# A change to a kernel

A Trainium2 kernel in raw Bass. Each change is traced through the code before it is run; then its result is given, and at the end why.

## The inputs

From the reference program:

~~~python
kernel_name = 'mk_adj_preln_d4_adj_r2_86c03c'
~~~

The reference program's inputs, by name, type and shape:

~~~text
x: float32 [4096, 64]
adj: float32 [4096, 4096]
L0_gnn_t: float32 [1]
L1_gnn_weight: float32 [64, 64]
L2_gnn_W: float32 [64, 64]
L2_gnn_b: float32 [64]
L3_gnn_W_gat: float32 [64, 64]
L3_gnn_a_gat: float32 [128, 1]
L3_gnn_w_ih_e: float32 [192, 128]
L3_gnn_w_hh_e: float32 [192, 64]
L3_gnn_b_ih_e: float32 [192]
L3_gnn_b_hh_e: float32 [192]
L3_gnn_w_ih_n: float32 [192, 64]
L3_gnn_w_hh_n: float32 [192, 64]
L3_gnn_b_ih_n: float32 [192]
L3_gnn_b_hh_n: float32 [192]
~~~

## The kernel

This version passes the check below.

~~~python
from contextlib import ExitStack
import numpy as np
import concourse.bass as bass
from concourse import mybir
F32 = mybir.dt.float32
F32R = mybir.dt.float32r
BF16 = mybir.dt.bfloat16
ALU = mybir.AluOpType
ACT = mybir.ActivationFunctionType
AX_X = mybir.AxisListType.X
P = 128
EPS = 1e-5
F_CONST, B_CONST, R_CONST = 1.0, 0.1, 0.01
ALPHA = 0.2
NEG_INF = -9000000000000000.0
ABSENT = -3.0e38
def gnn_stack(nc, x, adj, bd1, w2s, b2, wgat_t2, a2, wih_n_t, b_in, we1, we2, haug, out):
    N, D = x.shape
    RT = N // P
    IT = 4
    BLK = IT * P
    NB = N // BLK
    NQ = 4
    QC = N // NQ
    NT = N // P
    NS = NT // 2
    SQ = NS // NQ
    G3 = 3 * D
    EV = G3 + 2
    GT = 4
    NG = NT // GT
    NSLOT = 4
    turned_dram = nc.dram_tensor("turned_adj", (NB, NG, P, GT * BLK), F32, kind="Internal").ap()
    turned_chunks = turned_dram.rearrange("b (q g) p n -> b q p g n", q=NQ)
    adj_blocks = adj.rearrange("(b t p) j -> b p t j", t=IT, p=P)
    x_rows = x.rearrange("(t p) d -> p t d", p=P)
    out_rows = out.rearrange("(b t p) d -> b p t d", t=IT, p=P)
    with ExitStack() as ctx:
        def sb(name, shape, dt=F32):
            return ctx.enter_context(nc.sbuf_tensor(name, shape, dt))
        def sem(name):
            return ctx.enter_context(nc.semaphore(name))
        PS = ctx.enter_context(nc.psum_tensor("PS", [P, 8, 512], F32))
        TURN, ACC_A, ACC_P, ACC_M, ACC_N, TAIL, TAIL2 = 0, 2, 3, 4, 5, 6, 7
        G4 = PS[:, 4:8, :]
        U4 = PS[:, 0:2, 0:2 * G3].rearrange("p b (h g) -> p b h g", h=2)
        G1, U1 = PS[:, 6:7, :], PS[:, 0, :]
        WIDE = 1
        nat = sb("nat", [P, NQ, IT, QC])
        chunk = nat[:].rearrange("p q t (k n) -> p q (t k) n", n=BLK)
        spill = sb("spill", [P, NSLOT * GT * BLK])
        groups = spill[:].rearrange("p (g k n) -> p g k n", g=NSLOT, k=GT)
        H3T = spill[0:D, 0:N]
        low = spill[:, N:N + 4 * BLK].rearrange("p (k n) -> p k n", k=4)
        own = spill[:, N + 4 * BLK:N + 8 * BLK].rearrange("p (k n) -> p k n", k=4)
        pos = sb("pos", [P, 8, BLK], F32R)
        neg = sb("neg", [P, 4, BLK], F32R)
        X = sb("X", [P, RT, D])
        H_buf = sb("H_buf", [P, RT * 2 * D])
        H01 = H_buf[:].rearrange("p (t d) -> p t d", t=RT)
        H3 = H_buf[:, 0:RT * D].rearrange("p (t d) -> p t d", t=RT)
        RH, PN, NN, OO = (H_buf[:, RT * D + k * 2 * IT * D:RT * D + (k + 1) * 2 * IT * D]
                          .rearrange("p (k t d) -> p k t d", k=2, t=IT) for k in range(4))
        H2 = sb("H2", [P, RT, D])
        H3HL = sb("H3HL", [P, RT, 2 * D], F32R)
        hT = sb("hT", [D + 2, BLK])
        saved = sb("saved", [P, 4, BLK])
        diag_sq = sb("diag_sq", [P, IT, P])
        ident = sb("ident", [P, P])
        ones = sb("ones", [P, D])
        dN = sb("dN", [P, RT])
        b2_sb = sb("b2_sb", [P, D])
        b_in_sb = sb("b_in_sb", [P, D])
        bd1_sb = sb("bd1_sb", [P, 2 * D])
        w2s_sb = sb("w2s_sb", [P, D])
        wg_sb = sb("wg_sb", [D, 2 * D])
        a2_sb = sb("a2_sb", [D, 2])
        wn_sb = sb("wn_sb", [D, G3])
        we1_sb = sb("we1_sb", [P, EV])
        we2_sb = sb("we2_sb", [P, EV])
        haug_sb = sb("haug_sb", [D + 2, 512])
        v2_sb = sb("v2_sb", [P, G3])
        eps_sb = sb("eps_sb", [P, 1])
        LG = 8
        xc = sb("xc", [P, LG, D])
        sq = sb("sq", [P, LG, D])
        st = sb("st", [P, 5, LG])
        hrow = sb("hrow", [P, IT, D])
        wrow = sb("wrow", [P, IT, D])
        sgn_blk = sb("sgn_blk", [P, IT, NQ])
        pos_blk = sb("pos_blk", [P, IT, NQ])
        sgn_n = sb("sgn_n", [P, RT])
        pos_n = sb("pos_n", [P, RT])
        junk_a = sb("junk_a", [P, QC], BF16)
        junk_v = sb("junk_v", [P, QC], BF16)
        dsign = sb("dsign", [P, 2, RT])
        cnt = sb("cnt", [P, RT, 3])
        pen = sb("pen", [P, RT, 2])
        below_p = sb("below_p", [P, 1])
        any_below = sb("any_below", [1, 1], mybir.dt.int32)
        V = sb("V", [P, IT, 3])
        E = sb("E", [P, IT, 3])
        sm = sb("sm", [P, 4, IT])
        row_term = sb("row_term", [P, 2, IT])
        pr = sb("pr", [P, IT, 2])
        T1 = sb("T1", [P, IT, G3])
        TH = sb("TH", [P, 2, IT, 2 * D])
        x_loaded = [sem(f"x_loaded{i}") for i in range(RT // LG)]
        bd1_loaded = sem("bd1_loaded")
        w_loaded = sem("w_loaded")
        nat_loaded = [sem(f"nat_loaded{i}") for i in range(NQ)]
        ident_made = sem("ident_made")
        consts_made = sem("consts_made")
        prod_made = sem("prod_made")
        prod_saved = sem("prod_saved")
        turned = sem("turned")
        spilled = [sem(f"spilled{i}") for i in range(NSLOT)]
        step_used = sem("step_used")
        even_out = sem("even_out")
        odd_out = sem("odd_out")
        signs_done = sem("signs_done")
        above_done = sem("above_done")
        counts_taken = sem("counts_taken")
        masked = sem("masked")
        acc_full = sem("acc_full")
        acc_saved = sem("acc_saved")
        sums_a = sem("sums_a")
        var_ready = sem("var_ready")
        std_ready = sem("std_ready")
        h_ready = sem("h_ready")
        tail_ready = sem("tail_ready")
        rows_ready = sem("rows_ready")
        hT_made = sem("hT_made")
        hT_saved = sem("hT_saved")
        hT_block = sem("hT_block")
        diag_made = sem("diag_made")
        diag_wide = sem("diag_wide")
        v_ready = sem("v_ready")
        e_ready = sem("e_ready")
        p_ready = sem("p_ready")
        t_ready = sem("t_ready")
        g_ready = sem("g_ready")
        r_ready = sem("r_ready")
        pn_ready = sem("pn_ready")
        n_ready = sem("n_ready")
        out_ready = sem("out_ready")
        stored = sem("stored")
        below_counted = sem("below_counted")
        below_summed = sem("below_summed")
        any_below_ready = sem("any_below_ready")
        block = ctx.enter_context(nc.Block())
        def over_blocks(eng, body, last_apart):
            body(0, True, False)
            with eng.Fori(1, NB - 1 if last_apart else NB) as b:
                body(b, False, False)
            if last_apart:
                body(NB - 1, False, True)
        def either_way(eng, pass3):
            eng.wait_ge(any_below_ready, 1)
            some = eng.value_load(any_below[0:1, 0:1], min_val=0, max_val=1)
            with eng.If(some != 0):
                pass3(True)
            with eng.Else():
                pass3(False)
        def sums_saved(b, below):
            return 2 * NB + b * (4 if below else 2)
        def group_free(eng, b, g):
            if not (isinstance(b, int) and b == 0 and g < NSLOT):
                eng.wait_ge(spilled[g % NSLOT], 16 * (b * (NG // NSLOT) + g // NSLOT))
        def all_spilled(eng):
            for k in range(NSLOT):
                eng.wait_ge(spilled[k], 16 * (NG // NSLOT) * NB)
        @block.sync
        def _(sp):
            for g in range(RT // LG):
                sp.dma_start(X[:, g * LG:(g + 1) * LG, :], x_rows[:, g * LG:(g + 1) * LG, :]).then_inc(x_loaded[g], 16)
            sp.dma_start(bd1_sb[:], bd1).then_inc(bd1_loaded, 16)
            def load_adj(b, q):
                sp.dma_start(nat[:, q, :, :], adj_blocks[b, :, :, q * QC:(q + 1) * QC]).then_inc(nat_loaded[q], 16)
            def spill_group(b, g):
                sp.wait_ge(even_out, b * NS + (g + 1) * GT // 2)
                sp.wait_ge(odd_out, b * NS + (g + 1) * GT // 2)
                sp.dma_start(turned_dram[b, g], spill[:, (g % NSLOT) * GT * BLK:(g % NSLOT + 1) * GT * BLK])\
                  .then_inc(spilled[g % NSLOT], 16)
            def load_turned(b, q):
                sp.dma_start(chunk[:, q, :, :].rearrange("p (g k) n -> p g (k n)", k=GT),
                             turned_chunks[b, q]).then_inc(nat_loaded[q], 16)
            for q in range(NQ):
                load_adj(0, q)
            with sp.Fori(1, NB) as b:
                for q in range(NQ):
                    spill_group(b - 1, 2 * q)
                    spill_group(b - 1, 2 * q + 1)
                    sp.wait_ge(turned, (b - 1) * NT + (q + 1) * 2 * SQ + 4)
                    load_adj(b, q)
            for g in range(NG):
                spill_group(NB - 1, g)
            for k in range(NSLOT):
                sp.wait_ge(spilled[k], 16 * (NG // NSLOT) * (NB - 1))
            sp.wait_ge(turned, NB * NT)
            sp.wait_ge(signs_done, NB * NQ * IT)
            sp.wait_ge(above_done, NB * NQ * IT)
            for q in range(NQ):
                load_turned(0, q)
            all_spilled(sp)
            for p in (1, 2):
                if p == 2:
                    for q in range(NQ):
                        sp.wait_ge(step_used, (NB - 1) * NS + (q + 1) * SQ)
                        load_turned(0, q)
                with sp.Fori(1, NB) as b:
                    for q in range(NQ):
                        sp.wait_ge(step_used, ((p - 1) * NB + b - 1) * NS + (q + 1) * SQ)
                        load_turned(b, q)
        @block.gpsimd
        def _(pool):
            nc.gpsimd.memset(ident[:], 0.0)
            pool.drain()
            nc.gpsimd.affine_select(out=ident[:], in_=ident[:], compare_op=ALU.not_equal, fill=1.0, base=0,
                                    pattern=[[-1, P]], channel_multiplier=1).then_inc(ident_made, 1)
            with nc.allow_non_contiguous_dma(reason="the diagonal"):
                loads = [(w2s_sb, w2s), (wg_sb, wgat_t2), (a2_sb, a2), (wn_sb, wih_n_t),
                         (we1_sb, we1), (we2_sb, we2), (haug_sb, haug),
                         (b2_sb, b2.to_broadcast([P, D])), (b_in_sb, b_in.to_broadcast([P, D]))]
                for dst, src in loads:
                    pool.dma_start(dst[:, 0:src.shape[1]], src).then_inc(w_loaded, 16)
                diag = bass.AP(tensor=adj.tensor, offset=adj.offset, ap=[[N + 1, P], [P * (N + 1), RT], [1, 1]])
                pool.dma_start(dN[:].rearrange("p (t o) -> p t o", o=1), diag).then_inc(w_loaded, 16)
            with pool.Fori(0, NB) as b:
                pool.wait_ge(out_ready, b * IT + IT)
                pool.dma_start(out_rows[b], X[:, bass.ds(b * IT, IT), :]).then_inc(stored, 16)
            pool.wait_ge(stored, 16 * NB)
        N_LOADS = 10
        @block.tensor
        def _(pe):
            def turn(b, s):
                if s % SQ == 0:
                    pe.wait_ge(nat_loaded[(s // SQ) % NQ], 16 * (b + s // NS + 1))
                for c in (2 * s, 2 * s + 1):
                    q, k = (c // (2 * SQ)) % NQ, c % (2 * SQ)
                    for it in range(IT):
                        ins = pe.transpose(PS[:, TURN + c % 2, it * P:(it + 1) * P],
                                           nat[:, q, it, k * P:(k + 1) * P], ident[:])
                    ins.then_inc(turned, 1)
            def products(p, b, s, below):
                cs = (2 * s, 2 * s + 1)
                for c in cs:
                    A = groups[:, (c // GT) % NSLOT, c % GT, :] if p == 0 else chunk[:, c // (2 * SQ), c % (2 * SQ), :]
                    if p == 0:
                        ins = pe.matmul(PS[:, ACC_A, :], H01[:, c, :], A, start=c == 0, stop=c == NT - 1)
                    else:
                        half = slice(D * (c % 2), D * (c % 2) + D)
                        ins = pe.matmul(PS[half, ACC_A, :], (H2, H3)[p - 1][:, c, :], A, start=c < 2, stop=c >= NT - 2)
                if p == 2:
                    if s == NS - 1:
                        ins.then_inc(sums_a, 1)
                    for c in cs if below else ():
                        half = slice(D * (c % 2), D * (c % 2) + D)
                        pe.matmul(PS[half, ACC_N, :], H3[:, c, :], low[:, c % 4, :], start=c < 2, stop=c >= NT - 2)
                    if s == 0 and not (isinstance(b, int) and b == 0):
                        pe.wait_ge(acc_saved, sums_saved(b, below))
                    for c in cs:
                        ins = pe.matmul(PS[:, ACC_P, :], H3HL[:, c, :], pos[:, c % 8, :], start=c == 0, stop=c == NT - 1)
                    for c in cs if below else ():
                        ins = pe.matmul(PS[:, ACC_M, :], H3HL[:, c, :], neg[:, c % 4, :], start=c == 0, stop=c == NT - 1)
                if p > 0:
                    ins.then_inc(step_used, 1)
                elif s == NS - 1:
                    ins.then_inc(acc_full, 1)
            def tail12(p, b):
                pe.wait_ge(acc_saved, p * NB + b + 1)
                for it in range(IT):
                    rows = saved[:, 0, it * P:(it + 1) * P]
                    w, n = ((bd1_sb, 2 * D), (w2s_sb, D))[p]
                    ins = pe.matmul(PS[:, TAIL, it * n:(it + 1) * n], rows, w[:], start=True, stop=True)
                ins.then_inc(tail_ready, 1)
            def turn_h3(b):
                for it in range(IT):
                    ins = pe.transpose(PS[0:D, TAIL2, it * P:(it + 1) * P], hrow[:, it, :], ident[:])
                ins.then_inc(hT_made, 1)
            def tail3(b, it, below):
                cols = slice(it * P, (it + 1) * P)
                if it == 0:
                    pe.wait_ge(acc_saved, sums_saved(b + 1, below))
                    pe.wait_ge(hT_block, b + 1)
                elif below:
                    pe.wait_ge(pn_ready, b * IT + it)
                G = G1[:, 0, :] if below else G4[:, it, :]
                U = U1[:, 0:G3] if below else U4[:, it // 2, it % 2, :]
                pe.matmul(G, hT[:, cols], haug_sb[:], start=True, stop=False, skip_group_check=True)
                pe.matmul(G[:, D:D + EV], saved[:, 1, cols], we1_sb[:], start=False, stop=not below, skip_group_check=True)
                if below:
                    pe.matmul(G[:, D:D + EV], saved[:, 2, cols], we2_sb[:], start=False, stop=True, skip_group_check=True)
                    pe.matmul(U1[:, G3:2 * G3], saved[:, 3, cols], v2_sb[:], start=True, stop=True)
                ins = pe.matmul(U, saved[:, 0, cols], v2_sb[:], start=True, stop=True)
                if below or it == IT - 1:
                    ins.then_inc(tail_ready, 1)
            def widen_diag(b, below):
                pe.wait_ge(diag_made, b + 1)
                if not below and not (isinstance(b, int) and b == 0):
                    pe.wait_ge(t_ready, b)
                pe.matmul(PS[0:D, WIDE, :], ones[:], diag_sq[:].rearrange("p t q -> p (t q)"),
                          start=True, stop=True).then_inc(diag_wide, 1)
            def pass_block(p, below=False):
                def body(b, first, last):
                    for s in range(NS):
                        if p == 0:
                            pe.wait_ge(even_out, b * NS + s + 1)
                            pe.wait_ge(odd_out, b * NS + s + 1)
                            if not (last and s == NS - 1):
                                turn(b, s + 1)
                        elif s % SQ == 0:
                            pe.wait_ge(nat_loaded[s // SQ], 16 * (p * NB + b + 1))
                        if s == 0 and not first:
                            pe.wait_ge(acc_saved, p * NB + b if p < 2 else sums_saved(b - 1, below) + (2 if below else 1))
                        if first and p == 0 and (2 * s) % LG == 0:
                            pe.wait_ge(h_ready, 2 * s // LG + 1)
                        if first and p > 0 and s == 0:
                            pe.wait_ge(rows_ready, p * NB)
                        if p == 2:
                            pe.wait_ge(masked, b * NS + s + 1)
                        if not first and p == 1 and s == 8:
                            pe.wait_ge(rows_ready, NB + b)
                        products(p, b, s, below)
                        if not first and p < 2 and s == 2:
                            tail12(p, b - 1)
                        if not first and p == 1 and s == 8:
                            turn_h3(b - 1)
                        if not first and p == 2 and s in ((1, 4, 7, 10) if below else (1, 2, 3, 4)):
                            tail3(b - 1, (s - 1) // (3 if below else 1), below)
                        if p == 2 and s == 11:
                            widen_diag(b, below)
                return body
            pe.wait_ge(ident_made, 1)
            pe.wait_ge(consts_made, 1)
            turn(0, 0)
            pe.wait_ge(bd1_loaded, 16)
            over_blocks(pe, pass_block(0), True)
            pe.wait_ge(w_loaded, 16 * N_LOADS)
            pe.matmul(PS[:, TAIL2, 0:2], wg_sb[:], a2_sb[:], start=True, stop=True)
            pe.matmul(PS[:, TAIL2, 2:2 + G3], wg_sb[:], wn_sb[:], start=True, stop=True).then_inc(prod_made, 1)
            tail12(0, NB - 1)
            pe.wait_ge(below_counted, 1)
            pe.matmul(PS[0:1, TAIL2, 0:1], below_p[:], ones[:, 0:1], start=True, stop=True).then_inc(below_summed, 1)
            over_blocks(pe, pass_block(1), False)
            tail12(1, NB - 1)
            pe.wait_ge(rows_ready, 2 * NB)
            turn_h3(NB - 1)
            pe.wait_ge(hT_saved, NB)
            def pass3(below):
                over_blocks(pe, pass_block(2, below), False)
                for it in range(IT):
                    tail3(NB - 1, it, below)
            either_way(pe, pass3)
        @block.scalar
        def _(act):
            def out_even(b, s):
                g, k = divmod(2 * s, GT)
                act.wait_ge(turned, b * NT + 2 * s + 1)
                if k == 0:
                    group_free(act, b, g)
                nc.scalar.copy(groups[:, g % NSLOT, k, :], PS[:, TURN, :]).then_inc(even_out, 1)
            def count_signs(b, s, first):
                q, it = s // SQ, s % SQ
                act.drain()
                if s == 0 and not first:
                    act.wait_ge(counts_taken, b)
                nc.scalar.activation(junk_a[:], nat[:, q, it, :], ACT.Sign,
                                     accum_out=sgn_blk[:, it, q:q + 1]).then_inc(signs_done, 1)
            def save(p, b):
                act.wait_ge(*((acc_full, b + 1) if p == 0 else (step_used, (b + 1) * NS)))
                nc.scalar.copy(saved[:, 0, :], PS[:, ACC_A, :]).then_inc(acc_saved, 1)
            def deviations(n_before, tiles):
                act.wait_ge(var_ready, n_before + 1)
                nc.scalar.activation(st[:, 3, 0:tiles], st[:, 2, 0:tiles], ACT.Sqrt, bias=eps_sb[:],
                                     scale=1.0 / D).then_inc(std_ready, 1)
            def save_h3t(b):
                act.wait_ge(hT_made, b + 1)
                nc.scalar.copy(H3T[:, bass.ds(b * BLK, BLK)], PS[0:D, TAIL2, :]).then_inc(hT_saved, 1)
            def fetch_hT(b):
                nc.scalar.copy(hT[0:D, :], H3T[:, bass.ds(b * BLK, BLK)]).then_inc(hT_block, 1)
            def a1(u, G, n):
                act.wait_ge(v_ready, u + 1)
                nc.scalar.activation(E[:, 0:n, :], V[:, 0:n, :], ACT.Exp)
                nc.scalar.activation(TH[:, 0, 0:n, :], G[:, :, D:3 * D], ACT.Tanh, scale=0.5).then_inc(e_ready, 1)
            def a2_(u, U, n):
                act.wait_ge(p_ready, u + 1)
                for k in range(n):
                    src = U[:, 0:G3] if n == 1 else U[:, k // 2, k % 2, :]
                    ins = nc.scalar.activation(T1[:, k, :], src, ACT.Copy, scale=pr[:, k, 0:1])
                ins.then_inc(t_ready, 1)
            def a3(u, n):
                act.wait_ge(g_ready, u + 1)
                nc.scalar.activation(TH[:, 1, 0:n, :], T1[:, 0:n, 0:2 * D], ACT.Tanh, scale=0.5).then_inc(r_ready, 1)
            def a4(u, n):
                act.wait_ge(pn_ready, u + 1)
                nc.scalar.activation(NN[:, :, 0:n, :], PN[:, :, 0:n, :], ACT.Tanh).then_inc(n_ready, 1)
            def tail3_step(b, s, below):
                if below:
                    t, k = divmod(s - 2, 3)
                    if not 0 <= t < IT:
                        return
                    u, G, U, n = b * IT + t, G1, U1, 1
                else:
                    if s not in (6, 8, 10):
                        return
                    k, u, G, U, n = (s - 6) // 2, b, G4, U4, IT
                if k == 0:
                    a1(u, G, n)
                if k == 1:
                    a2_(u, U, n)
                    a3(u, n)
                if k == 2:
                    a4(u, n)
            def pass_block(p, below=False):
                def body(b, first, last):
                    for s in range(NS):
                        if p == 0:
                            out_even(b, s)
                        if not first and s == 0 and p < 2:
                            save(p, b - 1)
                        if p == 0 and first and s // SQ + 1 < RT // LG and s % 2 == 0:
                            deviations(2 * (s // SQ + 1) + s % SQ // 2, LG)
                        if p == 0:
                            count_signs(b, s, first)
                        if not first and p < 2 and s == 5:
                            deviations(2 * (RT // LG) + p * NB + b - 1, IT)
                        if not first and p == 1 and s == 10:
                            save_h3t(b - 1)
                        if p == 2:
                            if not first:
                                tail3_step(b - 1, s, below)
                            if s == (NS - 2 if below else 9):
                                fetch_hT(b)
                return body
            act.wait_ge(consts_made, 1)
            for n in range(2):
                deviations(n, LG)
            over_blocks(act, pass_block(0), True)
            save(0, NB - 1)
            deviations(2 * (RT // LG) + NB - 1, IT)
            all_spilled(act)
            over_blocks(act, pass_block(1), False)
            save(1, NB - 1)
            deviations(2 * (RT // LG) + 2 * NB - 1, IT)
            save_h3t(NB - 1)
            act.drain()
            def pass3(below):
                over_blocks(act, pass_block(2, below), False)
                for s in range(NS):
                    tail3_step(NB - 1, s, below)
            either_way(act, pass3)
        @block.vector
        def _(dve):
            def wide(col, n):
                return col.rearrange("p (t o) -> p t o", o=1).to_broadcast([P, n, D])
            def norm_a(src, tiles):
                dve.tensor_reduce(st[:, 0, 0:tiles], src, AX_X, ALU.add)
                dve.drain()
                dve.tensor_scalar(st[:, 1, 0:tiles], st[:, 0, 0:tiles], 1.0 / D, None, ALU.mult)
                dve.drain()
                dve.tensor_tensor(xc[:, 0:tiles, :], src, wide(st[:, 1, 0:tiles], tiles), ALU.subtract)
                dve.drain()
                dve.tensor_tensor(sq[:, 0:tiles, :], xc[:, 0:tiles, :], xc[:, 0:tiles, :], ALU.mult)
                dve.drain()
                dve.tensor_reduce(st[:, 2, 0:tiles], sq[:, 0:tiles, :], AX_X, ALU.add).then_inc(var_ready, 1)
            def norm_b(dst, tiles, n_before):
                dve.wait_ge(std_ready, n_before + 1)
                dve.reciprocal(st[:, 4, 0:tiles], st[:, 3, 0:tiles])
                dve.drain()
                return dve.scalar_tensor_tensor(dst, xc[:, 0:tiles, :], 0.0, wide(st[:, 4, 0:tiles], tiles),
                                                ALU.max, ALU.mult)
            def out_odd(b, s):
                g, k = divmod(2 * s + 1, GT)
                dve.wait_ge(turned, b * NT + 2 * s + 2)
                if k == 1:
                    group_free(dve, b, g)
                dve.tensor_copy(groups[:, g % NSLOT, k, :], PS[:, TURN + 1, :]).then_inc(odd_out, 1)
            def count_above(b, s):
                q, it = s // SQ, s % SQ
                dve.drain()
                dve.tensor_scalar(junk_v[:], nat[:, q, it, :], 0.0, None, ALU.is_gt, ALU.add,
                                  accum_out=pos_blk[:, it, q:q + 1]).then_inc(above_done, 1)
            def take_counts(b):
                dve.drain()
                dve.wait_ge(signs_done, (b + 1) * NQ * IT)
                dve.tensor_reduce(sgn_n[:, bass.ds(b * IT, IT)], sgn_blk[:], AX_X, ALU.add)
                dve.tensor_reduce(pos_n[:, bass.ds(b * IT, IT)], pos_blk[:], AX_X, ALU.add).then_inc(counts_taken, 1)
            def tail1_a(b):
                t = bass.ds(b * IT, IT)
                dve.wait_ge(tail_ready, b + 1)
                Q = PS[:, TAIL, :].rearrange("p (t n) -> p t n", t=IT)
                dve.tensor_tensor(wrow[:], Q[:, :, 0:D], H01[:, t, 0:D], ALU.mult)
                dve.tensor_tensor(X[:, t, :], X[:, t, :], Q[:, :, D:2 * D], ALU.add)
                dve.drain()
                dve.tensor_reduce(row_term[:, 0, :], wrow[:], AX_X, ALU.add)
                dve.drain()
                dve.tensor_scalar(row_term[:, 1, :], row_term[:, 0, :], -R_CONST, F_CONST, ALU.mult, ALU.add)
                dve.drain()
                dve.tensor_tensor(X[:, t, :], X[:, t, :], wide(row_term[:, 1, :], IT), ALU.add)
                dve.drain()
                norm_a(X[:, t, :], IT)
            def tail1_b(b):
                norm_b(H2[:, bass.ds(b * IT, IT), :], IT, 2 * (RT // LG) + b).then_inc(rows_ready, 1)
            def tail2_a(b):
                t = bass.ds(b * IT, IT)
                dve.wait_ge(tail_ready, NB + b + 1)
                Q = PS[:, TAIL, 0:IT * D].rearrange("p (t n) -> p t n", t=IT)
                dve.tensor_tensor(X[:, t, :], X[:, t, :], b2_sb[:].rearrange("p (o d) -> p o d", o=1).to_broadcast([P, IT, D]), ALU.add)
                dve.drain()
                dve.tensor_tensor(X[:, t, :], X[:, t, :], Q, ALU.add)
                dve.drain()
                norm_a(X[:, t, :], IT)
            def tail2_b(b):
                t = bass.ds(b * IT, IT)
                norm_b(hrow[:], IT, 2 * (RT // LG) + NB + b)
                dve.drain()
                dve.tensor_copy(H3[:, t, :], hrow[:])
                dve.tensor_copy(H3HL[:, t, 0:D], hrow[:])
                dve.drain()
                dve.tensor_tensor(H3HL[:, t, D:2 * D], hrow[:], H3HL[:, t, 0:D].bitcast(F32), ALU.subtract).then_inc(rows_ready, 1)
            def mask(b, s, below):
                b, s = b + s // NS, s % NS
                if s % SQ == 0:
                    dve.wait_ge(nat_loaded[s // SQ], 16 * (2 * NB + b + 1))
                dve.wait_ge(step_used, NB * NS + b * NS + s + 1 - (2 if below else 4))
                cs = (2 * s, 2 * s + 1)
                for c in cs:
                    A = chunk[:, c // (2 * SQ), c % (2 * SQ), :]
                    ins = dve.tensor_scalar(pos[:, c % 8, :], A, 0.0, None, ALU.is_gt)
                for c in cs if below else ():
                    A = chunk[:, c // (2 * SQ), c % (2 * SQ), :]
                    dve.tensor_scalar(neg[:, c % 4, :], A, 0.0, None, ALU.is_lt)
                    dve.tensor_scalar(low[:, c % 4, :], A, 0.0, None, ALU.min)
                if below:
                    dve.drain()
                for c in cs if below else ():
                    A = chunk[:, c // (2 * SQ), c % (2 * SQ), :]
                    ins = dve.tensor_scalar(A, A, 0.0, None, ALU.max)
                ins.then_inc(masked, 1)
            def make_diag(b):
                dve.tensor_tensor(diag_sq[:], ident[:].rearrange("p (o q) -> p o q", o=1).to_broadcast([P, IT, P]),
                                  dN[:, bass.ds(b * IT, IT)].rearrange("p (t o) -> p t o", o=1).to_broadcast([P, IT, P]),
                                  ALU.mult).then_inc(diag_made, 1)
            def own_terms(b, below):
                dve.wait_ge(diag_wide, b + 1)
                dve.wait_ge(hT_block, b + 1)
                W = PS[0:D, WIDE, :]
                for k, op in ((0, ALU.max), (1, ALU.is_gt), (2, ALU.is_lt), (3, ALU.min))[:4 if below else 2]:
                    dve.scalar_tensor_tensor(own[0:D, k, :], W, 0.0, hT[0:D, :], op, ALU.mult)
            def save3(b, below):
                dve.drain()
                dve.wait_ge(sums_a, b + 1)
                for n, (k, bank) in enumerate(((0, ACC_A), (3, ACC_N), (1, ACC_P), (2, ACC_M)) if below
                                              else ((0, ACC_A), (1, ACC_P))):
                    if n == 1:
                        dve.wait_ge(step_used, (NB + b + 1) * NS)
                    dve.tensor_tensor(saved[:, k, :], PS[:, bank, :], own[:, k, :], ALU.subtract).then_inc(acc_saved, 1)
            def last_dim(ap, n, w):
                return ap.rearrange("p (t o) -> p t o", o=1).to_broadcast([P, n, w])
            def d1(u, t, G, n):
                dve.wait_ge(tail_ready, 2 * NB + u + 1)
                ev = G[:, :, 4 * D:4 * D + 2]
                dve.tensor_scalar(V[:, 0:n, 0:2], ev, ALPHA, None, ALU.mult)
                dve.drain()
                dve.tensor_tensor(V[:, 0:n, 0:2], V[:, 0:n, 0:2], ev, ALU.max)
                dve.drain()
                dve.tensor_tensor(V[:, 0:n, 0:2], V[:, 0:n, 0:2], pen[:, t, :], ALU.add)
                dve.memset(V[:, 0:n, 2:3], NEG_INF)
                dve.drain()
                dve.tensor_reduce(sm[:, 0, 0:n], V[:, 0:n, :], AX_X, ALU.max)
                dve.drain()
                dve.tensor_tensor(V[:, 0:n, :], V[:, 0:n, :], last_dim(sm[:, 0, 0:n], n, 3), ALU.subtract).then_inc(v_ready, 1)
            def d2(u, t, n):
                dve.wait_ge(e_ready, u + 1)
                dve.tensor_tensor(V[:, 0:n, :], E[:, 0:n, :], cnt[:, t, :], ALU.mult)
                dve.drain()
                dve.tensor_reduce(sm[:, 1, 0:n], V[:, 0:n, :], AX_X, ALU.add)
                dve.drain()
                dve.reciprocal(sm[:, 2, 0:n], sm[:, 1, 0:n])
                dve.drain()
                dve.tensor_tensor(pr[:, 0:n, :], E[:, 0:n, 0:2], last_dim(sm[:, 2, 0:n], n, 2), ALU.mult).then_inc(p_ready, 1)
            def d3(u, G, n, below):
                dve.wait_ge(t_ready, u + 1)
                if below:
                    dve.scalar_tensor_tensor(T1[:, 0, :], U1[:, G3:2 * G3], pr[:, 0, 1:2], T1[:, 0, :], ALU.mult, ALU.add)
                    dve.drain()
                dve.tensor_tensor(T1[:, 0:n, 0:2 * D], T1[:, 0:n, 0:2 * D], G[:, :, 6 * D:8 * D], ALU.add).then_inc(g_ready, 1)
                dve.tensor_tensor(T1[:, 0:n, 2 * D:G3], T1[:, 0:n, 2 * D:G3],
                                  b_in_sb[:].rearrange("p (o d) -> p o d", o=1).to_broadcast([P, n, D]), ALU.add)
            def d4(u, G, n):
                dve.wait_ge(r_ready, u + 1)
                for k, hn in ((0, G[:, :, 0:D]), (1, G[:, :, 5 * D:6 * D])):
                    dve.scalar_tensor_tensor(RH[:, k, 0:n, :], TH[:, k, 0:n, 0:D], 1.0, hn, ALU.add, ALU.mult)
                dve.drain()
                dve.scalar_tensor_tensor(PN[:, 1, 0:n, :], RH[:, 1, 0:n, :], 0.5, T1[:, 0:n, 2 * D:G3], ALU.mult, ALU.add)
                dve.scalar_tensor_tensor(PN[:, 0, 0:n, :], RH[:, 0, 0:n, :], 0.5, G[:, :, 3 * D:4 * D], ALU.mult, ALU.add)\
                    .then_inc(pn_ready, 1)
            def d5(u, t, n):
                dve.wait_ge(n_ready, u + 1)
                for k in range(2):
                    dve.tensor_tensor(OO[:, k, 0:n, :], H3[:, t, :], NN[:, k, 0:n, :], ALU.subtract)
                dve.drain()
                for k in range(2):
                    dve.scalar_tensor_tensor(OO[:, k, 0:n, :], TH[:, k, 0:n, D:2 * D], 1.0, OO[:, k, 0:n, :], ALU.add, ALU.mult)
            def d6(t, n):
                dve.drain()
                dve.tensor_tensor(OO[:, 0, 0:n, :], OO[:, 0, 0:n, :], OO[:, 1, 0:n, :], ALU.add)
                dve.tensor_tensor(NN[:, 0, 0:n, :], NN[:, 0, 0:n, :], NN[:, 1, 0:n, :], ALU.add)
                dve.drain()
                dve.scalar_tensor_tensor(RH[:, 0, 0:n, :], OO[:, 0, 0:n, :], 0.5, NN[:, 0, 0:n, :], ALU.mult, ALU.add)
                dve.drain()
                dve.tensor_tensor(RH[:, 1, 0:n, :], RH[:, 0, 0:n, :], last_dim(dN[:, t], n, D), ALU.mult)
                dve.drain()
                dve.tensor_tensor(X[:, t, :], X[:, t, :], RH[:, 1, 0:n, :], ALU.add).then_inc(out_ready, n)
            def tail3_step(b, s, below):
                if below:
                    it, k = divmod(s - 2, 3)
                    if not 0 <= it < IT:
                        return
                    u, t, G, n = b * IT + it, bass.ds(b * IT + it, 1), G1, 1
                else:
                    if s not in (6, 8, 10, 12, 14):
                        return
                    k, u, t, G, n = (s - 6) // 2, b, bass.ds(b * IT, IT), G4, IT
                if k == 0:
                    d1(u, t, G, n)
                if k == 1:
                    d2(u, t, n)
                    d3(u, G, n, below)
                if k == 2:
                    d4(u, G, n)
                if k == (2 if below else 3):
                    d5(u, t, n)
                if k == (2 if below else 4):
                    d6(t, n)
            def pass_block(p, below=False):
                def body(b, first, last):
                    for s in range(NS):
                        if p == 0:
                            out_odd(b, s)
                        if p == 0 and first and (g := s // SQ + 1) < RT // LG:
                            if s % SQ == 0:
                                first_norm(g)
                            if s % SQ == 2:
                                second_norm(g)
                        if p == 0:
                            count_above(b, s)
                            if s == NS - 1:
                                take_counts(b)
                        if p < 2 and not first and s == 3:
                            (tail1_a, tail2_a)[p](b - 1)
                        if p < 2 and not first and s == 6:
                            (tail1_b, tail2_b)[p](b - 1)
                        if p == 2:
                            if s == 0 and not first:
                                save3(b - 1, below)
                            ahead = 0 if below else 2
                            if first and s == 0:
                                for k in range(ahead):
                                    mask(b, k, below)
                            if not (last and s + ahead >= NS):
                                mask(b, s + ahead, below)
                            if not first:
                                tail3_step(b - 1, s, below)
                            if s == 5:
                                make_diag(b)
                            if s == (NS - 1 if below else 13):
                                own_terms(b, below)
                return body
            def first_norm(g):
                t = slice(g * LG, (g + 1) * LG)
                dve.wait_ge(x_loaded[g], 16)
                norm_a(X[:, t, :], LG)
                norm_b(H01[:, t, 0:D], LG, 2 * g)
                dve.drain()
                dve.scalar_tensor_tensor(X[:, t, :], H01[:, t, 0:D], -B_CONST, X[:, t, :], ALU.mult, ALU.add)
            def second_norm(g):
                t = slice(g * LG, (g + 1) * LG)
                dve.drain()
                norm_a(X[:, t, :], LG)
                norm_b(H01[:, t, D:2 * D], LG, 2 * g + 1).then_inc(h_ready, 1)
            def take_products():
                dve.wait_ge(w_loaded, 16 * N_LOADS)
                dve.wait_ge(prod_made, 1)
                for w, k in ((we1_sb, 0), (we2_sb, 1)):
                    dve.tensor_copy(w[:, G3:G3 + 1], PS[:, TAIL2, k:k + 1])
                    dve.tensor_copy(w[:, G3 + 1:EV], PS[:, TAIL2, 1 - k:2 - k])
                dve.tensor_copy(v2_sb[:], PS[:, TAIL2, 2:2 + G3])
            def count_rows():
                dve.drain()
                dve.tensor_scalar(dsign[:, 0, :], dN[:], 0.0, None, ALU.is_gt)
                dve.tensor_scalar(dsign[:, 1, :], dN[:], 0.0, None, ALU.is_lt)
                dve.tensor_tensor(sgn_n[:], pos_n[:], sgn_n[:], ALU.subtract)
                dve.drain()
                dve.tensor_reduce(below_p[:], sgn_n[:], AX_X, ALU.add).then_inc(below_counted, 1)
                dve.tensor_tensor(cnt[:, :, 0], pos_n[:], dsign[:, 0, :], ALU.subtract)
                dve.tensor_tensor(cnt[:, :, 1], sgn_n[:], dsign[:, 1, :], ALU.subtract)
                dve.drain()
                dve.tensor_tensor(sgn_n[:], cnt[:, :, 0], cnt[:, :, 1], ALU.add)
                dve.tensor_scalar(pen[:], cnt[:, :, 0:2], 0.0, ABSENT, ALU.is_equal, ALU.mult)
                dve.drain()
                dve.tensor_scalar(cnt[:, :, 2], sgn_n[:], -1.0, float(N), ALU.mult, ALU.add)
                dve.wait_ge(below_summed, 1)
                dve.tensor_scalar(any_below[:], PS[0:1, TAIL2, 0:1], 0.0, None, ALU.not_equal).then_inc(any_below_ready, 1)
            dve.memset(eps_sb[:], EPS)
            dve.memset(ones[:], 1.0)
            dve.memset(hT[:], 1.0)
            dve.memset(V[:], NEG_INF).then_inc(consts_made, 1)
            first_norm(0)
            second_norm(0)
            over_blocks(dve, pass_block(0), True)
            tail1_a(NB - 1)
            tail1_b(NB - 1)
            take_products()
            count_rows()
            over_blocks(dve, pass_block(1), False)
            tail2_a(NB - 1)
            tail2_b(NB - 1)
            all_spilled(dve)
            dve.memset(own, 0.0)
            def pass3(below):
                over_blocks(dve, pass_block(2, below), True)
                save3(NB - 1, below)
                for s in range(NS):
                    tail3_step(NB - 1, s, below)
            either_way(dve, pass3)
def kernel(**inputs):
    import concourse.bacc as bacc
    from concourse.bass_utils import run_bass_kernel_spmd
    a = {k: np.asarray(v) for k, v in inputs.items()}
    D = a["x"].shape[1]
    f32 = np.float32
    bd1 = np.zeros((2 * D, 2 * D), f32)
    bd1[:D, :D] = np.eye(D, dtype=f32)
    bd1[D:, D:] = a["L1_gnn_weight"]
    twice = lambda w: np.concatenate([w, w], axis=0)
    wih_e = a["L3_gnn_w_ih_e"]
    haug = np.zeros((D + 2, 8 * D), f32)
    for base, k, cols in ((0, "e", "rzn"), (5 * D, "n", "rz")):
        whh, bih, bhh = a[f"L3_gnn_w_hh_{k}"], a[f"L3_gnn_b_ih_{k}"], a[f"L3_gnn_b_hh_{k}"]
        haug[:D, base:base + D] = whh[2 * D:].T
        haug[D + 1, base:base + D] = bhh[2 * D:]
        haug[:D, base + D:base + 3 * D] = whh[:2 * D].T
        haug[D, base + D:base + 3 * D] = bih[:2 * D]
        haug[D + 1, base + D:base + 3 * D] = bhh[:2 * D]
        if "n" in cols:
            haug[D, base + 3 * D:base + 4 * D] = bih[2 * D:]
    arrays = {
        "x": a["x"], "adj": a["adj"], "bd1": bd1, "w2s": twice(a["L2_gnn_W"]),
        "b2": a["L2_gnn_b"].reshape(1, D),
        "wgat_t2": np.concatenate([a["L3_gnn_W_gat"].T, a["L3_gnn_W_gat"].T], axis=1),
        "a2": np.concatenate([a["L3_gnn_a_gat"][:D], a["L3_gnn_a_gat"][D:]], axis=1),
        "wih_n_t": a["L3_gnn_w_ih_n"].T,
        "b_in": a["L3_gnn_b_ih_n"][2 * D:].reshape(1, D),
        "we1": twice(wih_e[:, :D].T), "we2": twice(wih_e[:, D:].T), "haug": haug,
    }
    nc = bacc.Bacc("TRN2", target_bir_lowering=False, num_devices=1)
    args, maps = [], {}
    for name, v in arrays.items():
        v = np.ascontiguousarray(v)
        maps[f"in_{name}"] = v
        args.append(nc.dram_tensor(f"in_{name}", v.shape, mybir.dt.from_np(v.dtype), kind="ExternalInput").ap())
    out = nc.dram_tensor("out", a["x"].shape, F32, kind="ExternalOutput").ap()
    gnn_stack(nc, *args, out)
    r = run_bass_kernel_spmd(nc, [maps], core_ids=[0])
    return r.results[0]["out"]
~~~

## The check

Each version is built for the chip and then run in the instruction-level simulator with its race detector on. The run must end, and the outputs must be finite and agree with the reference within bounds. A version can fail by a data race, a semaphore race, a deadlock, NaN or inf, wrong values, a read of memory that it has not written, or a refusal by the build. The simulator fills memory that was never written with NaN and refuses most reads of bytes that still belong to an earlier tile.

## Change 1, to the kernel above

~~~diff
--- before.py
+++ after.py
@@ -295,10 +295,8 @@
                 ins = pe.matmul(U, saved[:, 0, cols], v2_sb[:], start=True, stop=True)
                 if below or it == IT - 1:
                     ins.then_inc(tail_ready, 1)
-            def widen_diag(b, below):
+            def widen_diag(b):
                 pe.wait_ge(diag_made, b + 1)
-                if not below and not (isinstance(b, int) and b == 0):
-                    pe.wait_ge(t_ready, b)
                 pe.matmul(PS[0:D, WIDE, :], ones[:], diag_sq[:].rearrange("p t q -> p (t q)"),
                           start=True, stop=True).then_inc(diag_wide, 1)
             def pass_block(p, below=False):
@@ -311,6 +309,8 @@
                                 turn(b, s + 1)
                         elif s % SQ == 0:
                             pe.wait_ge(nat_loaded[s // SQ], 16 * (p * NB + b + 1))
+                        if p == 2 and s == 0:
+                            widen_diag(b)
                         if s == 0 and not first:
                             pe.wait_ge(acc_saved, p * NB + b if p < 2 else sums_saved(b - 1, below) + (2 if below else 1))
                         if first and p == 0 and (2 * s) % LG == 0:
@@ -328,8 +328,6 @@
                             turn_h3(b - 1)
                         if not first and p == 2 and s in ((1, 4, 7, 10) if below else (1, 2, 3, 4)):
                             tail3(b - 1, (s - 1) // (3 if below else 1), below)
-                        if p == 2 and s == 11:
-                            widen_diag(b, below)
                 return body
             pe.wait_ge(ident_made, 1)
             pe.wait_ge(consts_made, 1)
@@ -544,10 +542,9 @@
                                   ALU.mult).then_inc(diag_made, 1)
             def own_terms(b, below):
                 dve.wait_ge(diag_wide, b + 1)
-                dve.wait_ge(hT_block, b + 1)
                 W = PS[0:D, WIDE, :]
                 for k, op in ((0, ALU.max), (1, ALU.is_gt), (2, ALU.is_lt), (3, ALU.min))[:4 if below else 2]:
-                    dve.scalar_tensor_tensor(own[0:D, k, :], W, 0.0, hT[0:D, :], op, ALU.mult)
+                    dve.scalar_tensor_tensor(own[0:D, k, :], W, 0.0, H3T[:, bass.ds(b * BLK, BLK)], op, ALU.mult)
             def save3(b, below):
                 dve.drain()
                 dve.wait_ge(sums_a, b + 1)
@@ -659,14 +656,14 @@
                             if first and s == 0:
                                 for k in range(ahead):
                                     mask(b, k, below)
+                            if s == 1:
+                                own_terms(b, below)
                             if not (last and s + ahead >= NS):
                                 mask(b, s + ahead, below)
                             if not first:
                                 tail3_step(b - 1, s, below)
-                            if s == 5:
-                                make_diag(b)
-                            if s == (NS - 1 if below else 13):
-                                own_terms(b, below)
+                            if s == 5 and not last:
+                                make_diag(b + 1)
                 return body
             def first_norm(g):
                 t = slice(g * LG, (g + 1) * LG)
@@ -719,6 +716,8 @@
             tail2_b(NB - 1)
             all_spilled(dve)
             dve.memset(own, 0.0)
+            make_diag(0)
+            dve.wait_ge(hT_saved, NB)
             def pass3(below):
                 over_blocks(dve, pass_block(2, below), True)
                 save3(NB - 1, below)
~~~

### Trace

1. The hunks in order.
- `widen_diag` loses its `below` argument and the wait `pe.wait_ge(t_ready, b)`. It writes PSUM bank 1 (`WIDE`), partitions 0:D.
- PE pass 2 calls `widen_diag(b)` at s == 0, after `nat_loaded[0]` and before the `acc_saved` wait.
- The call at s == 11 goes.
- `own_terms` loses `hT_block` and reads `H3T[:, ds(b*BLK, BLK)]` instead of `hT[0:D]`.
- DVE runs `own_terms(b)` at s == 1, before that step's `mask`. At s == 5 it runs `make_diag(b + 1)`, unless last.
- Before the branch DVE gains `make_diag(0)` and `wait_ge(hT_saved, NB)`.

2. Sizes. The views of `spill` need N + 8*BLK = NSLOT*GT*BLK = 8192, so N = 4096. Then NT = 32, NS = 16, SQ = 4, NB = 8. Since haug has 8D = 512 columns, D = 64. `U4` covers banks 0 and 1: it = 0,1 use bank 0 and it = 2,3 use bank 1. In the below branch `U1` is bank 0 and `G1` bank 6, so bank 1 belongs to WIDE alone.

3. Does `widen_diag(b)` overwrite U4 data that ACT still reads once `t_ready` is gone? Before block b, bank 1 was last filled by `tail3(b-2, 2..3)` at PE block b-1, s = 3,4. ACT reads it in `a2_(b-2)`, whose last copy raises `t_ready` to b-1. DVE waits for this in `d3(b-2)` at block b-1, s = 8 (`dve.wait_ge(t_ready, u + 1)`). `make_diag(b)` is issued at s = 5, before it, so `diag_made` proves nothing here. But PE at block b-1, s = 15 waits `masked >= (b-1)*16 + 16`. That increment comes from `mask(b-1, 15)`, issued at DVE iteration 13, behind d3 on a strict FIFO queue. With b = 2: a2_(0) gives t_ready 1, d3 passes, masked reaches 32, PE leaves block 1, and only then widens. The removed wait is covered.

4. Can PE write U4 in bank 1 while DVE still reads W, or destroy W first? `tail3(b-1)` runs at s = 1,2,3,4. At s = 1,2 it writes bank 0 and G banks 4,5. At s = 3 it writes bank 1, following `pe.wait_ge(masked, b * NS + s + 1)`, that is 16b+4. The fourth mask of the block is `mask(b, 3)`, issued at DVE iteration 1 (ahead = 2). In that iteration `own_terms(b)` stands above the mask call. So the semaphore reaches 16b+4 only after both W reads. One step earlier would have been open: at s = 2 only `mask(b, 2)` is known. Bank 1 is untouched at that step, so the placement is just sufficient. The final `tail3(NB-1, ...)` comes after the whole loop, far behind `own_terms(7)`.

5. Bank 1 at block 0: its last users were TURN+1 transposes, read by `out_odd` on DVE in pass 0. `diag_made >= 1` comes from DVE after all of them, so the first widen is ordered. Bank 1 has no user in pass 1.

6. In the below branch, widen(b) against `own_terms(b-1)`: the latter is at DVE block b-1, s = 1, and `make_diag(b)` at s = 5 follows it. `diag_made >= b+1` therefore orders them. The other branch has the same edge.

7. `diag_sq` reuse: `make_diag(b+1)` at s = 5 overwrites what `widen_diag(b)` reads. DVE has already waited `diag_wide >= b+1` in `own_terms(b)` at s = 1, and that increment sits on the matmul itself. For b = 0: make_diag(0) gives 1, PE widens, diag_wide = 1, own_terms(0), make_diag(1) gives 2. Middle b = 4: diag_made 6 comes after diag_wide 5. Last: b = 6 makes diag 7 (count 8), and b = 7 has `last` true because DVE uses `last_apart=True`. Total 8 matches PE's final wait of 8. The index (b+1)*4 with b <= 6 ends at column 32 of `dN`, in bounds.

8. Inputs of make_diag(0): `dN` is covered by `w_loaded` at 160 in `take_products`. `ident` is covered through PE, which waited `ident_made` before the transposes whose `turned` DVE awaited.

9. H3T: who writes it? ACT `save_h3t(b)` for b = 0..7, each incrementing `hT_saved`. DVE waits for 8, all of them, before either branch. Later writers of `spill` are `low` and `own`, from column 4096 up, while H3T is columns 0:4096. ACT's `fetch_hT` only reads H3T. The bytes equal those copied to hT, and the block index is the same b, so the values are unchanged. ACT already slices H3T with `bass.ds` at a loop value. The operand mix is one PSUM input, one SBUF input and an SBUF output from partition 0, inside the limit of one PSUM tensor input that the Trainium skill's PSUM page gives.

10. Without `hT_block` on DVE, is hT still safe? DVE no longer reads it. PE keeps `pe.wait_ge(hT_block, b + 1)` for tail3. ACT rewrites hT at s = 9 of block b after a1(b-1), whose `v_ready` follows `tail_ready` of the last tail3(b-1) matmul. In the below branch, fetch at s = 14 follows a1 of tile 3 at s = 11, released by PE's it = 3 group. Both are ordered.

11. `own` lifetime: own_terms(b) at s = 1 follows save3(b-1) at s = 0 on the same FIFO, so the old terms are consumed first. save3(b) begins with `dve.drain()`, one block later, before any rewrite. Partitions 64..127 stay zero from the memset. The memset followed by the partial overwrite is a same-queue write pair, with the masks between them.

12. Deadlock at startup: DVE waits hT_saved 8, which needs ACT's save_h3t(7), PE's turn_h3(7) and `rows_ready` 16. The last is raised in tail2_b(7), before DVE's wait. DVE then reads `any_below`, which it produced earlier.

13. Deadlock in the loop: DVE s = 1 needs widen(b). PE reaches it after block b-1 and `nat_loaded[0]`, needing diag_made from block b-1. PE's block b-1 needs masks up to 15, issued at DVE iteration 13, or 15 in the below branch. Both precede DVE block b. `nat_loaded[0]` for block b needs only step_used of block b-1's first quarter. save3(b-1) needs sums_a and step_used of block b-1 only. Nothing loops back. In the below branch PE at s = 1 waits `mask(b,1)`, behind own_terms, which needs only the s = 0 widen already issued.

14. Accumulation bits: the widen has `start=True, stop=True` in bank 1. No group is open there, since U matmuls are single start/stop. ACC banks 2..5 are untouched.

15. Weighing. The riskiest new access is DVE's read of bank 1 against tail3's write at s = 3, closed by `pe.wait_ge(masked, b * NS + s + 1)` with own_terms placed above `mask(b, 3)`. Next is the removed `t_ready`, closed transitively through d3 and masked. No fault remains, so the forecast is a pass.

Verdict before the run: it passes the check (chance of passing: 92 in 100).

### Result

The version failed with a data race.

~~~text
RaceCondition: Single-core race (core 0)
WRITE(spill) without proper synchronization with prior op READ(spill) which is DVE instruction #585, but this WRITE is only synchronized with DVE instructions through #584.
Prior Instruction I-4246 : DVE TensorTensor wait:S[sums_a]>=R[DVE_DVE_over_blocks_fori_4239_i_snap_4242] out=[dt.float32@saved_set:[[2048, 128], [1, 512]]] in=[dt.float32@PS_set+1024:[[4096, 128], [1, 512]], dt.float32@spill_set+6144:[[8192, 128], [1, 512]]] op=AluOpType.subtract  update:S[acc_saved]++1
Current Instruction I-4263 : DVE TensorScalarPtr out=[dt.float32@spill_set+6144:[[8192, 64], [1, 512]]] in=[dt.float32@PS_set+512:[[4096, 64], [1, 512]], 0, dt.float32@spill_set:R[DVE_tmp_4268][[8192, 64], [1, 512]]] op0=AluOpType.max reverse0=False op1=AluOpType.mult reverse1=False apply_transpose=False is_tensor_scalar_addr=False is_scalar_tensor_tensor=True is_tensor_tensor_scan=False negate_second_output=False 
~~~

## Trying a fix

The message sets a DVE read of `spill_set+6144`, DVE instruction #585, against a later DVE write there, ordered only through #584. As N + 4*BLK = 6144, this is `own[:, 0, :]`: `save3(b - 1, below)` subtracts it, then `own_terms(b, below)` rewrites partitions 0:64. The change moved `own_terms` to s == 1. Between them stand only waits and `mask(b, 2)`, without a drain in the branch that is not below; `diag_wide` leads back to `make_diag(b)`, issued before the read. At s == 13 the drains of `tail3_step` stood between. Step 11 took queue order for completion. A repair must complete every `save3` read before any `own` write. A `dve.drain()` opening `own_terms` does so for both `k`, and all four below, without moving the call that must precede `mask(b, 3)`.

~~~diff
--- before.py
+++ after.py
@@ -542,4 +542,5 @@
                                   ALU.mult).then_inc(diag_made, 1)
             def own_terms(b, below):
+                dve.drain()
                 dve.wait_ge(diag_wide, b + 1)
                 W = PS[0:D, WIDE, :]
~~~

The drain completes both subtractions of `save3(b - 1)` before the new terms are written, and at b = 0 it also completes the memset of `own`. It waits on no other engine, so it adds no cycle and alters no count. The risk left is a second fault hidden behind the first, in bank 1, `diag_sq` or `hT`; their edges through `masked`, `diag_made`, `diag_wide` and `v_ready` hold on a recount, so a pass is likely. Chance of passing: 91 in 100.

The patched version passed the check.

The pass confirms that the drain removes the reported race; the patched version was not run on a chip. The patch supplies the missing edge and keeps the change. Of "only waits and `mask(b, 2)`": the second subtraction also stands there. In the below branch the drain in `mask(b, 0)` already orders the reads. A drain ending `save3` would also do.

## Why change 1 failed

In this check a DVE write needs a drain or semaphore edge after an earlier DVE read of the same bytes; the message and the pass bear this out. Likely only the checker objects: the Trainium skill's PSUM page calls the queue strict FIFO, its VectorE page measures read-after-write, which one intervening op removes, and three ops intervene here.

The trace in hindsight. Step 11 went wrong. It says "own_terms(b) at s = 1 follows save3(b-1) at s = 0 on the same FIFO, so the old terms are consumed first", taking issue order for completion. It then cites the drain in `save3(b)`, "one block later", which cannot order an earlier write. Listing the calls from the one to the other would have shown it: `save3`, `mask(b, 2, below)`, a `tail3_step` that returns at once, `own_terms`, with no drain after the read in the branch without `below`.

Step 11 also closed the memset of `own` as a "same-queue write pair, with the masks between them". The order in the failing version is the chain from `make_diag(0)` through `diag_made` and `diag_wide`, since that op follows the memset. In the patched version the drain orders it as well.

Step 15 then says "No fault remains", which is false for the same reason as step 11. Steps 3, 4 and 7 recount correctly, as does the edge that step 6 gives for both branches.

To carry over. When a DVE write is moved earlier in a loop body, list every drain and semaphore edge between the last DVE read of those bytes and the write's new place. For this checker, order on the DVE queue alone is not enough.
